# A change to a kernel

A Trainium2 kernel in raw Bass. Each change is traced through the code before it is run; then its result is given, and at the end why.

## The inputs

From the reference program:

~~~python
kernel_name = 'mk_decoder_preln_d1_seqx_r8_20c5a9'
~~~

The reference program's inputs, by name, type and shape:

~~~text
x: float32 [8, 128, 128]
ctx_1024: float32 [8, 128, 128]
L0_attn_Wq: float32 [128, 128]
L0_attn_Wk: float32 [128, 128]
L0_attn_Wv: float32 [128, 128]
L0_attn_Wo: float32 [128, 128]
L0_attn_log_c: float32 []
L0_attn_log_beta: float32 []
L0_xattn_igate_kernel: float32 [384, 4]
L0_xattn_igate_bias: float32 [4]
L0_xattn_fgate_kernel: float32 [384, 4]
L0_xattn_fgate_bias: float32 [4]
L0_xattn_outnorm_scale: float32 [128]
L0_ffn_router_w: float32 [8, 128]
L0_ffn_gate_w: float32 [8, 128, 256]
L0_ffn_gate_b: float32 [8, 256]
L0_ffn_up_w: float32 [8, 128, 256]
L0_ffn_up_b: float32 [8, 256]
L0_ffn_down_w: float32 [8, 256, 128]
L0_ffn_down_b: float32 [8, 128]
~~~

## The kernel

This version passes the check below. Parts that the changes do not touch are left out, as marked.

~~~python
import numpy as np
import concourse.bass as bass
from concourse import mybir
from contextlib import ExitStack
B, S, D = 8, 128, 128
NT = B * S
H, DH = 16, 8
XH, XD = 4, 32
E, F, FC = 8, 256, 2
CB = 4
NCH = B // CB
CT = CB * S
PB = 2
NP = B // PB
PT_ = PB * S
ACT_AT = {(13, 1): [("front", 0, 0)], (14, 2): [("front", 0, 2)], (14, 6): [("front", 0, 3)], (16, 2): [("rows", 0)],
          (17, 5): [("rows", 1), ("rows", 2), ("rows", 3)], (17, 6): [("front", 0, 4)],
          (20, 4): [("back", 0, 0), ("back", 0, 1), ("front", 1, 0), ("back", 0, 2), ("front", 1, 2)],
          (20, 5): [("front", 1, 3), ("back", 0, 6), ("front", 1, 4), ("rows", 4)],
          (21, 1): [("back", 0, 7), ("rows", 5), ("back", 0, 8), ("rows", 6), ("rows", 7)],
          (24, 2): [("back", 1, 0)], (29, 1): [("back", 1, 6)], (30, 1): [("back", 1, 7)], (31, 2): [("back", 1, 8)]}
DVE_AT = {(8, 3): [("stat", 0)], (12, 1): [("stat", 1)], (12, 4): [("stat", 2)], (13, 3): [("stat", 3)],
# ... lines 23 to 33 left out
PE_AT = {(13, 5): [("front", 0, 1)], (14, 1): [("front", 0, 2)], (14, 5): [("front", 0, 3)],
# ... lines 35 to 41 left out
POOL_BLOCKS = 2
WAIT_BIAS = 10
HALF = S // 2
NU = 2 * B
M0 = NU + 6
WS = 3
LOWS = 2 * NCH
UW = 768
SLOTS = 8
LN_EPS, ATT_EPS, HEAD_EPS = 1e-5, 1e-8, 1e-6
FAR = 1e30
C_ID = 0
C_BLK = 128
C_CM = 256
C_NSEL = 320
C_COL = C_NSEL
(K_ONE, K_C, K_G1, K_G2, K_M3, K_M36, K_EPS, K_SEPS, K_R8, K_HALF, K_1, K_HEPS, K_EPSB) = range(13)
C_IOTA = C_COL + 16
C_TOT = C_IOTA + CB * E
B_ID = 0
B_SEL = 128
B_SEL2 = B_SEL + 8
B_MASK = B_SEL2 + 2 * S
B_SLOT = B_MASK + S
B_HEAD = B_SLOT + 2
B_NSEL = B_HEAD + XH
B_TOT = B_NSEL + CB
LN_SHIFT = float(np.exp(2 * (0.693 - 0.25)))
def constants():
# ... lines 71 to 90 left out
    c[:, C_IOTA:] = np.tile(np.arange(E), CB)[None, :]
# ... lines 92 to 108 left out
def head_rows():
    p = np.arange(128)
    return (8 * (p // 32 % 2) + 2 * (p % 4) + p // 64) * DH + p // 4 % DH
def stack_rows():
    r = np.zeros((128, 4, PT_), np.float32)
    row = np.arange(128)
    r[(row // DH % SLOTS == 6) & (row % DH >= 3) & (row % DH < 6)] = 1.0
    return r.astype(mybir.dt.np(mybir.dt.bfloat16))
def decoder_layer(nc, x, ctx, ctx_t, wq_t, wk_t, wv_t, wo_t, log_c, log_beta, gates_k, gates_b,
# ... lines 118 to 121 left out
    ALU, ACT, AX = mybir.AluOpType, mybir.ActivationFunctionType, mybir.AxisListType
    es = ExitStack()
    with es:
        def sb(name, shape, dt=fp32):
            return es.enter_context(nc.sbuf_tensor(name, shape, dt))
        def over(old, shape, dt=fp32, at=0):
            n = int(np.prod(shape[1:]))
            axes = " ".join("abcd"[:len(shape) - 1])
            flat = old[0:shape[0], at:at + n]
            flat = flat if dt == fp32 else flat.bitcast(dt)
            return flat.rearrange(f"p ({axes}) -> p {axes}", **dict(zip("abcd", shape[1:])))
        def sem(name):
            return es.enter_context(nc.semaphore(name))
        q_dram = nc.dram_tensor("q_split", [NP, SLOTS, 2, 2, DH, 4, PT_], bf16, kind="Internal").ap()
        k_dram = nc.dram_tensor("k_split", [NP, SLOTS, 2, 2, DH, 4, PT_], bf16, kind="Internal").ap()
        n_dram = nc.dram_tensor("n_split", [NP, 2, 2, DH, 4, PT_], bf16, kind="Internal").ap()
# ... lines 138 to 141 left out
        headblk = cf[:, C_BLK:C_BLK + 128]
# ... lines 143 to 174 left out
        qk_sq = over(proj_mem, [128, 2, CT], at=2 * CT)
        wn = over(proj_mem, [128, 2, CT], at=4 * CT)
        r1 = over(proj_mem, [128, 2, CT], at=6 * CT)
# ... lines 178 to 181 left out
        split_mem = sb("split_mem", [128, NCH * SLOTS * CT])
        split = [split_mem[:, n * SLOTS * CT:(n + 1) * SLOTS * CT].bitcast(bf16)
                 .rearrange("p (s n t) -> p s n t", s=2, n=SLOTS) for n in range(NCH)]
# ... lines 185 to 187 left out
        sk_, sn_ = ([sb(f"{n}{k}", [128, 4, PT_], bf16) for k in range(2)] for n in ("stk", "stn"))
        sq_ = [sb(f"stq{k}", [128, 8 * PB, 2, HALF], bf16) for k in range(2)]
# ... lines 190 to 242 left out
        P1 = es.enter_context(nc.psum_tensor("P1", [128, 2, 512], fp32))
        P2 = es.enter_context(nc.psum_tensor("P2", [128, 2, 512], fp32))
        P3 = es.enter_context(nc.psum_tensor("P3", [128, 2, 512], fp32))
        PO = es.enter_context(nc.psum_tensor("PO", [128, 512], fp32))
        PM = es.enter_context(nc.psum_tensor("PM", [128, 512], fp32))
        names = ("cf_in par_in cb_in wqkv_in misc_in ctx_in exp_in stack0 out_done qsplit_done "
                 "q0_stored k0_stored n0_stored mv0_done mv1_done mv2_done r0_done xn_done tr_full xT_done v_full nrm_full hi_done "
                 "sq_done v_done wn_done split_b split_c split_done low_done par_a coef_done init_done chain_a "
                 "chain_d chain_p d2_full n1_full e2_done l1_done sqn_done wt_done lp_done ds_done pT_done "
                 "shift_done oT_done ge_done da_done sel_done prod_done dist_done nm_done o_copied o_done "
                 "x1_done gt_done causal_done nmT_full t_full pv_done oT_full wo_full g_full pre_done l1p_done "
                 "lf_done cs_full aT_done ar_full rm_done rx_done rt_full em_done enm_done ex_full dT_done cT_done hs_done hq_done hr_done lg_full "
                 "lg_done re_done rexp_done wts_done wT_full wT_done bias_full acc_done xhl_done w_ready "
# ... lines 256 to 258 left out
        sm = {n: sem(n) for n in names}
        x_in = [sem(f"x_in{c}") for c in range(NCH)]
        stored = [sem(f"stored{p}") for p in range(NP)]
        stack_in = [sem(f"stack_in{k}") for k in range(2)]
        block = es.enter_context(nc.Block())
        class At:
            def __init__(self, i, k):
                self.i, self.k = i, k
            def __add__(self, d):
                return At(self.i, self.k + d)
            def __sub__(self, d):
                return At(self.i, self.k - d)
            def there(self):
                return self.i is not None or 0 <= self.k < NU
            def n(self, more=0):
                v = self.k + more
                if self.i is None:
                    return v if v > 0 else None
                assert v > 0, "a wait on a register stays above zero"
                return self.i * 4 + v
            def batch(self, more=0):
                v = 2 * (self.k // 4) + (self.k % 2) + more
                if self.i is None:
                    return v
                assert v > 0, "a wait on a register stays above zero"
                return self.i * 2 + v
            def ends_batch(self):
                return self.k % 4 >= 2 and self.there()
        def wait(eng, name, n):
            if n is None or (isinstance(n, int) and n <= 0):
                return
            eng.wait_ge(sm[name], n)
        def pass_waits(eng):
            eng.sem_inc(sm["passed"], 1)
        def steps(step, first, last):
            for s in range(first, last + 1):
                step(At(None, s))
        def linker(eng, name):
            count = [0]
            def link(ins):
                count[0] += 1
                ins.then_inc(sm[name], 1)
                eng.wait_ge(sm[name], count[0])
            return link
        NO = {(k, c): 2 * k + c for k in range(3) for c in range(NCH)}
        MV = ("mv0_done", "mv1_done", "mv2_done")
        def chunk(t, c):
            return t[:, c * CB:(c + 1) * CB, :]
        def tok(t, c, b=None):
            return t[:, c * CT:(c + 1) * CT] if b is None else t[:, c * CT + b * S:c * CT + (b + 1) * S]
        def wide(t, *shape):
            return t.broadcast_to(list(shape))
        def load_stack(sp, bp, k, first=False):
            n = bass.ds(bp, 1)
            half = [slice(j * HALF, (j + 1) * HALF) for j in range(2)]
            if first:
                sp.wait_ge(sm["q0_stored"], 48)
            for j in range(2):
                q = q_dram[n, :, j, k].rearrange("a s d g (m t) -> (a s) d (g m) t", t=HALF)
                sp.dma_start(sq_[k][half[j], :, j, :], q).then_inc(stack_in[k], 16)
            if first:
                sp.wait_ge(sm["k0_stored"], 32)
            for j in range(2):
                sp.dma_start(sk_[k][half[j], :, :], k_dram[n, :, j, k].rearrange("a s d g t -> (a s) d (g t)")).then_inc(stack_in[k], 16)
            if first:
                sp.wait_ge(sm["n0_stored"], 16)
            for j in range(2):
                last = slice(j * HALF + HALF - DH, (j + 1) * HALF)
                sp.dma_start(sn_[k][last, :, :], n_dram[n, j, k].rearrange("a d g t -> (a d) (g t)")).then_inc(stack_in[k], 16)
        def front_banks(c):
            return (P1[:, 0, :], P1[:, 1, :]) if c == 0 else (P3[:, 0, :], P3[:, 1, :])
        def rows_bank(c):
            return PM[:, :] if c == 0 else P3[:, 0, :]
        def exp_bank(m):
            return P1[:, m % 2, :] if m < CB else P3[:, 0, :]
        def qk_bank(m):
            return P2[:, 0, :] if m < CB else PM[:, :]
        def cross_bank(m):
            return P2[:, 1, :] if m < CB else P3[:, 1, :]
        def back_banks(c):
            return (P1[:, 0, :], P1[:, 1, :]) if c == 0 else (P3[:, 0, :], P3[:, 1, :])
        def router_banks(c):
            return (PO[:, :], PO[:, :]) if c == 0 else (P3[:, 0, :], P3[:, 1, :])
        def y_bank(z, b):
            if z < 2 * E - 1:
                return PO[:, b * D:(b + 1) * D]
            return (PM[:, 0:D], P3[:, 0, 0:D], P3[:, 1, 0:D], PO[:, 0:D])[b]
        @block.sync
        def _(sp):
# ... lines 348 to 357 left out
            for k in range(2):
                sp.dma_start(sn_[k][:, :, :], stack_init).then_inc(sm["stack0"], 16)
            sp.dma_start(wo_sb[:, :], wo_t).then_inc(sm["misc_in"], 16)
            sp.dma_start(rw[:, :], router_t).then_inc(sm["misc_in"], 16)
            sp.dma_start(db[:, :], down_b).then_inc(sm["misc_in"], 16)
            sp.dma_start(gub[:, 0, :], gate_b).then_inc(sm["misc_in"], 16)
            sp.dma_start(gub[:, 1, :], up_b).then_inc(sm["misc_in"], 16)
            sp.dma_start(gb[:, :], gates_b.to_broadcast([128, 2 * XH])).then_inc(sm["misc_in"], 16)
            sp.dma_start(scale_row[:, :], norm_scale.to_broadcast([128, D])).then_inc(sm["misc_in"], 16)
            sp.dma_start(wg_raw[:, :, :], gates_k).then_inc(sm["misc_in"], 16)
            sp.dma_start(tri[:, :], const_t).then_inc(sm["misc_in"], 16)
            sp.wait_ge(sm["stack0"], 32)
            def store_slots(to, n, half, slots, done):
                cols = slice(n % 2 * PT_, (n % 2 + 1) * PT_)
                sp.dma_start(to[n, slots].rearrange("s j k d g t -> (j k d g) s t"),
                             split[n // 2][:, half, slots, cols]).then_inc(done, 16)
            def store_norms(n, done):
                cols = slice(n % 2 * PT_, (n % 2 + 1) * PT_)
                sp.dma_start(n_dram[n].rearrange("j k d g t -> (j k d g) t"), nsl[:, n // 2, cols]).then_inc(done, 16)
            def store_all(n):
                sp.wait_ge(sm["low_done"], n // 2 * 2 + 2)
                sp.wait_ge(sm["split_done"], n // 2 + 1)
                store_slots(q_dram, n, 0, slice(0, SLOTS), stored[n])
                store_slots(k_dram, n, 1, slice(0, SLOTS), stored[n])
                store_norms(n, stored[n])
            def next_stack(bp, k):
                sp.wait_ge(sm["d2_full"], bp * 4 + (2 * k - 2))
                sp.wait_ge(sm["n1_full"], bp * 4 + (2 * k - 2))
                load_stack(sp, bp, k)
            sp.wait_ge(sm["low_done"], 1)
            store_slots(q_dram, 0, 0, slice(7, 8), sm["q0_stored"])
            store_slots(q_dram, 0, 0, slice(0, 6), sm["q0_stored"])
            sp.wait_ge(sm["low_done"], 2)
            store_slots(k_dram, 0, 1, slice(0, 7), sm["k0_stored"])
            sp.wait_ge(sm["qsplit_done"], 1)
            store_slots(q_dram, 0, 0, slice(6, 7), sm["q0_stored"])
            sp.wait_ge(sm["split_done"], 1)
            store_slots(k_dram, 0, 1, slice(7, 8), sm["k0_stored"])
            store_norms(0, sm["n0_stored"])
            sp.wait_ge(sm["zeroed"], 1)
            for k in range(2):
                load_stack(sp, 0, k, first=True)
            store_all(1)
            sp.wait_ge(stored[1], 48)
            next_stack(1, 0)
            for n in range(2, NP):
                store_all(n)
            next_stack(1, 1)
# ... lines 406 to 426 left out
        def _(pool):
# ... lines 428 to 438 left out
            pool.memset(ctx1[:, :, :, XD], 1.0).then_inc(sm["init_done"], 1)
            pool.wait_ge(sm["cb_in"], 16)
            for c in range(NCH):
                pool.tensor_copy(split[c][:, 0, 7, :], cb[:, B_SLOT:B_SLOT + 1].to_broadcast([128, CT]))
                pool.tensor_copy(split[c][:, 1, 6, :], cb[:, B_SLOT + 1:B_SLOT + 2].to_broadcast([128, CT]))
            for c in range(NCH):
                for s in range(2):
                    pool.wait_ge(sm["hi_done"], 2 * c + s + 1)
                    others = split[c][:, 0, 1:3, :] if s == 0 else split[c][:, 1, 3:6:2, :]
                    pool.tensor_copy(others, split[c][:, s, s, :].unsqueeze(1).broadcast_to([128, 2, CT]))
                for s in range(2):
                    pool.wait_ge(sm["split_c"], 2 * c + s + 1)
                    first_mid, low = ((3, 5), (2, 0))[s]
                    pool.tensor_tensor(split[c][:, s, low, :], r1[:, s, :], split[c][:, s, first_mid, :],
                                       ALU.subtract).then_inc(sm["low_done"], 1)
            pool.wait_ge(sm["cf_in"], 16)
            def step(s):
# ... lines 456 to 473 left out
            def blocks(c):
                pool.wait_ge(sm["xblk_zero"], 16 * (c + 1))
                pool.wait_ge(sm["xT_done"], NO[1, c] + 1)
                for h in range(XH):
                    r = slice(h * XD, (h + 1) * XD)
                    link(pool.tensor_copy(xblk[c][r, :, h, :], tok(xT, c)[r, :].rearrange("p (b s) -> p b s", b=CB)))
                pool.sem_inc(sm["blk_done"], 1)
# ... lines 481 to 488 left out
            def prepare(z):
                w = wgu[:, z % E, :, :].rearrange("p g f -> p (g f)")
                hi = whi[z % WS][:, :, :].rearrange("p g f -> p (g f)")
                lo = wlo[z % WS][:, :, :].rearrange("p g f -> p (g f)")
                if z >= WS:
                    pool.wait_ge(sm["gu_full"], 2 * (z - WS) + 2)
                pool.tensor_copy(hi, w).then_inc(sm["whi_done"], 1)
                pool.wait_ge(sm["whi_done"], z + 1)
                pass_waits(pool)
                pool.tensor_tensor(lo, w, hi, ALU.subtract).then_inc(sm["w_ready"], 1)
            def add(z):
                pool.wait_ge(sm["y_done"], z + 1)
                if z == 0:
                    pool.wait_ge(sm["acc_done"], 1)
                wait(pool, "added", z)
                pool.tensor_tensor(chunk(acc, 0), chunk(acc, 0), yw[:, :, :], ALU.add).then_inc(sm["added"], 1)
# ... lines 505 to 511 left out
        def _(act):
            link = linker(act, "chain_a")
            A = act.activation
            act.preload_act_table_set("natural_log_exp_and_others")
            def parameters():
                act.wait_ge(sm["cf_in"], 16)
                act.wait_ge(sm["par_in"], 32)
                link(A(par_w[:, 0, :], par[:, :], ACT.Abs))
                link(A(par_w[:, 1, :], par_w[:, 0, :], ACT.Exp, scale=-1.0))
                A(par_w[:, 2, :], par_w[:, 1, :], ACT.Ln, bias=col(K_1)).then_inc(sm["par_ln"], 1)
            def rstd_start(n, var, eps, done, before, store):
                act.wait_ge(sm[before], n)
                link(A(store[0], var, ACT.Ln, bias=eps))
                A(store[1], store[0], ACT.Exp, scale=-0.5).then_inc(sm[done], 1)
            def norm_rstd(k, c):
                n = NO[k, c]
                wait(act, "xn_done", CB * (n - 1))
                rstd_start(CB * (c + 1), mv[:, n % 2, :, 1], eps_col[:, :], "r0_done", MV[k],
                           (rs[:, n % 2, 0, :], rs[:, n % 2, 1, :]))
            def evacuate_xT(n, src, dst):
                act.wait_ge(sm["tr_full"], n + 1)
                A(dst, src, ACT.Copy).then_inc(sm["xT_done"], 1)
            act.wait_ge(sm["init_done"], 1)
            norm_rstd(0, 0)
# ... lines 536 to 538 left out
            for c in range(NCH):
                wait(act, "nrm_full", 2 * c)
                for s in range(2):
                    act.wait_ge(sm["qk_full"], 2 * c + s + 1)
                    sign = 1.0 if s == 0 else -2.0
                    A(split[c][:, s, s, :], P1[:, s, :], ACT.Copy, scale=sign).then_inc(sm["hi_done"], 1)
                    A(qk_sq[:, s, :], P1[:, s, :], ACT.Square).then_inc(sm["sq_done"], 1)
                if c == 0:
                    evacuate_xT(NO[0, 1], PM[:, :], tok(xT, 1))
                act.wait_ge(sm["coef_done"], 1)
                wait(act, "split_done", c)
                for s in range(2):
                    act.wait_ge(sm["nrm_full"], 2 * c + s + 1)
                    bias = {} if s == 0 else {"bias": col(K_C)}
                    A(wn[:, s, :], P2[:, s, :], ACT.Identity, scale=coef[:, :], **bias).then_inc(sm["wn_done"], 1)
                act.wait_ge(sm["v_full"], c + 1)
                act.wait_ge(sm["init_done"], 2)
                for k in range(2):
                    va = vab[:, c * CB:(c + 1) * CB, k, 0:72].rearrange("p b (h n) -> p b h n", n=DH + 1)
                    A(va[:, :, :, 0:DH], P3[:, 0, :].rearrange("p (b k h n) -> p b k h n", b=CB, k=2, h=8)[:, :, k, :, :],
                      ACT.Copy)
                    for i in range(2):
# ... lines 561 to 567 left out
            def at(s, place):
                stages = dict(front=front, rows=rows, back=back)
                for stage, *which in ACT_AT.get((s, place), ()):
                    stages[stage](*which)
            def step(s):
# ... lines 573 to 576 left out
                def row(t, w=None):
                    r = t[:, :] if w is None else t[:, w, :]
                    return r.rearrange("p (i n) -> p i n", i=2)
# ... lines 580 to 589 left out
                if t.there():
                    wait(act, "t_full", t.n(1))
                    wait(act, "pv_done", t.n(-1))
                    if t.k == 0:
                        act.wait_ge(sm["low_done"], LOWS)
                        act.wait_ge(sm["split_done"], LOWS // 2)
                    A(row(pT, t.k % 2), P3[:, :, 0:384], ACT.Exp, scale=nbeta[:, :]).then_inc(sm["pT_done"], 1)
                x = s - 5
                if x.ends_batch():
                    act.wait_ge(sm["oT_full"], x.batch(1))
                    A(oT[:, :], PM[:, 0:128], ACT.Copy).then_inc(sm["oT_done"], 1)
                at(k_, 2)
                if u.there():
# ... lines 603 to 617 left out
                if t.there():
                    wait(act, "nmT_full", t.n(1))
                    wait(act, "t_full", t.n())
                    A(shift[0:24, :], PM[0:24, 0:64].bitcast(bf16), ACT.Copy).then_inc(sm["shift_done"], 1)
                at(k_, 6)
                if s.there():
# ... lines 624 to 627 left out
            def front(c, k):
# ... lines 629 to 632 left out
                if k == 2:
                    act.wait_ge(sm["tr_full"], n + 1)
                    A(tok(xT, c), rows_bank(c), ACT.Copy).then_inc(sm["xT_done"], 1)
                if k == 3:
                    act.wait_ge(sm["pre_done"], c + 1)
# ... lines 638 to 643 left out
            def rows(m):
                act.wait_ge(sm["ex_full"], m + 1)
                wait(act, "cT_done", m - 1)
                for h in range(XH):
                    at_ = m % CB * XH + h
                    last = A(dT[:, m % 2, h, :], exp_bank(m)[:, h * S:(h + 1) * S], ACT.Exp,
                             bias=aT[:, m // CB, at_:at_ + 1])
                last.then_inc(sm["dT_done"], 1)
            def back(c, k):
# ... lines 653 to 660 left out
                if k == 6:
                    evacuate_xT(n, back_banks(c)[0], tok(x3T, c))
                    act.wait_ge(sm["xT_done"], n + 1)
                    A(tok(xhi, c), tok(x3T, c), ACT.Copy).then_inc(sm["xhi_done"], 1)
                if k == 7:
# ... lines 666 to 671 left out
            def silu(z):
                for f in range(FC):
                    one = z % E * FC + f
                    act.wait_ge(sm["gu_full"], z * 2 + f + 1)
                    wait(act, "h_done", z * 2 + f - 1)
                    A(sil[:, f, :], (P1, P2)[f][:, 0, :], ACT.Silu, bias=gub[:, 0, one:one + 1]).then_inc(sm["sil_done"], 1)
            def scaled(z):
                act.wait_ge(sm["y_full"], z + 1)
                act.wait_ge(sm["wts_done"], 1)
                wait(act, "added", z)
                for b in range(CB):
                    last = A(yw[:, b, :], PO[:, b * D:(b + 1) * D], ACT.Copy, scale=wts[:, b, z:z + 1])
                last.then_inc(sm["y_done"], 1)
# ... lines 685 to 693 left out
        def _(dve):
            link = linker(dve, "chain_d")
            V = dve
            V.memset(sq_[0][:, :, :, :], 0.0)
            V.memset(sq_[1][:, :, :, :], 0.0).then_inc(sm["zeroed"], 1)
            def parameters():
                dve.wait_ge(sm["par_in"], 32)
                dve.wait_ge(sm["cf_in"], 16)
                link(V.tensor_scalar(par_w[:, 3, :], par[:, :], 0.0, None, ALU.max))
                dve.wait_ge(sm["par_ln"], 1)
                link(V.tensor_tensor(par_w[:, 3, :], par_w[:, 3, :], par_w[:, 2, :], ALU.add))
                V.tensor_scalar(nbeta[:, :], par_w[:, 3, 1:2], 0.5, -0.25, ALU.add, ALU.mult)
                V.scalar_tensor_tensor(coef[:, :], par_w[:, 3, 0:1], col(K_C), col(K_ONE), ALU.mult,
                                       ALU.add).then_inc(sm["coef_done"], 1)
            def refine(var, eps, r0, t, r):
                link(V.tensor_tensor(t, r0, r0, ALU.mult))
                link(V.scalar_tensor_tensor(t, var, eps, t, ALU.add, ALU.mult))
                link(V.tensor_scalar(t, t, -0.5, 1.5, ALU.mult, ALU.add))
                link(V.tensor_tensor(r, r0, t, ALU.mult))
            def inverse_root(var, eps, t, half, r):
                i32 = mybir.dt.int32
                link(V.tensor_scalar(t, var, eps, None, ALU.add))
                V.tensor_scalar(half, var, eps, -0.5, ALU.add, ALU.mult)
                link(V.tensor_scalar(r.bitcast(i32), t.bitcast(i32), 1, None, ALU.logical_shift_right))
                link(V.tensor_scalar(r.bitcast(i32), r.bitcast(i32), -1, 0x5F3759DF, ALU.mult, ALU.add))
                for _ in range(3):
                    link(V.tensor_tensor(t, r, r, ALU.mult))
                    link(V.tensor_tensor(t, t, half, ALU.mult))
                    link(V.scalar_tensor_tensor(r, t, 1.5, r, ALU.add, ALU.mult))
            def norm_stats(k, src, c):
                p = NO[k, c] % 2
                for b in range(CB):
                    last = V.bn_stats(bst[:, p, b, :], src[:, c * CB + b, :])
                link(last)
                for b in range(CB):
                    V.bn_aggr(mv[:, p, b, :], bst[:, p, b, :]).then_inc(sm[MV[k]], 1)
            def norm_rows(n, src, c):
                p = n % 2
                if n != NO[2, 1]:
                    dve.wait_ge(sm["r0_done"], n + 1)
                    refine(mv[:, p, :, 1], LN_EPS, rs[:, p, 1, :], rs[:, p, 2, :], rs[:, p, 4, :])
                wait(dve, "tr_full", n)
                for b in range(CB):
                    V.tensor_scalar(xn[:, b, :], src[:, c * CB + b, :], mv[:, p, b, 0:1], rs[:, p, 4, b:b + 1],
                                    ALU.subtract, ALU.mult).then_inc(sm["xn_done"], 1)
            for c in range(NCH):
                dve.wait_ge(x_in[c], 16)
# ... lines 741 to 744 left out
            dve.wait_ge(sm["misc_in"], 144)
            V.tensor_tensor(wg[:, :], wg_raw[:, 1, :], wg_raw[:, 2, :], ALU.add).then_inc(sm["wg_done"], 1)
            for c in range(NCH):
                for s in range(2):
                    sp_ = split[c][:, s]
                    first = sp_[:, s, :]
                    mid = sp_[:, 3:5, :] if s == 0 else sp_[:, 2:5:2, :]
                    dve.wait_ge(sm["sq_done"], 2 * c + s + 1)
                    wait(dve, "low_done", 2 * c)
                    V.scalar_tensor_tensor(r1[:, s, :], P1[:, s, :], (1.0, -2.0)[s], first, ALU.mult,
                                           ALU.subtract).then_inc(sm["split_b"], 1)
                    dve.wait_ge(sm["split_b"], 2 * c + s + 1)
                    V.tensor_copy(mid, r1[:, s, :].unsqueeze(1).broadcast_to([128, 2, CT])).then_inc(sm["split_c"], 1)
                for s in range(2):
                    dve.wait_ge(sm["wn_done"], 2 * c + s + 1)
                    link(V.scalar_tensor_tensor(w1[:, s, :], wn_top[:, s, :], col(K_G1), wn[:, s, :], ALU.mult, ALU.add))
                    link(V.scalar_tensor_tensor(w2[:, s, :], w1_top[:, s, :], col(K_G2), w1[:, s, :], ALU.mult, ALU.add))
                    if s == 0:
                        V.tensor_copy(split[c][:, 0, 6, :], w2_top[:, 0, :]).then_inc(sm["qsplit_done"], 1)
                V.tensor_scalar(split[c][:, 1, 7, :], w2_top[:, 1, :], col(K_M3), None, ALU.mult)
                V.tensor_scalar(nsl[:, c, :], w2_top[:, 1, :], col(K_M36), None, ALU.mult).then_inc(sm["split_done"], 1)
            def at(s, place):
                stages = dict(front=front, rows=rows, outs=outs, back=back, stat=stat)
                for stage, *which in DVE_AT.get((s, place), ()):
                    stages[stage](*which)
            def step(s):
                k_ = s.k
                def row(t, w):
                    return t[:, w, :].rearrange("p (i n) -> p i n", i=2)
# ... lines 774 to 799 left out
                if low.there():
# ... lines 801 to 806 left out
                    V.tensor_reduce(m[:, :, 2:4], d[:, :, 256:384].rearrange("p i (j n) -> p i j n", j=2), AX.X, ALU.min,
                                    negate=True).then_inc(sm["nm0_done"], 1)
                at(k_, 3)
                if s.there():
# ... lines 811 to 814 left out
                if t.ends_batch():
                    dve.wait_ge(sm["o_rec_done"], t.batch(1))
                    V.tensor_tensor(o_n[:, bl, :, :], o_sb[:, :, 0:DH],
                                    o_rec[:, :].unsqueeze(2).broadcast_to([128, H, DH]), ALU.mult).then_inc(sm["o_done"], 1)
                at(k_, 4)
                if low.there():
# ... lines 821 to 847 left out
            def stat(b):
                p = NO[1, b // CB] % 2
                dve.wait_ge(sm["x1_done"], b + 1)
                link(V.bn_stats(bst[:, p, b % CB, :], x1[:, b, :]))
                V.bn_aggr(mv[:, p, b % CB, :], bst[:, p, b % CB, :]).then_inc(sm["mv1_done"], 1)
            def front(c, k):
                n = NO[1, c]
                f = [gf[:, c, i, :].rearrange("p (b h) -> p b h", b=CB) for i in range(4)]
                G = front_banks(c)[1]
                if k == 1:
                    norm_rows(n, x1, c)
                if k == 3:
                    dve.wait_ge(sm["g_full"], c + 1)
                    V.tensor_tensor(gpre[:, c, :, :], G[:, 0:32].rearrange("p (b h) -> p b h", b=CB),
                                    gb[:, :].unsqueeze(1).broadcast_to([128, CB, 2 * XH]), ALU.add).then_inc(sm["pre_done"], 1)
                    dve.wait_ge(sm["pre_done"], c + 1)
                    link(V.tensor_scalar(f[1], gpre[:, c, :, XH:], 0.0, None, ALU.min))
# ... lines 865 to 871 left out
                if k == 5:
                    dve.wait_ge(sm["ar_full"], c + 1)
                    R = front_banks(c)[0][0:CB * XH, 0:S]
# ... lines 875 to 882 left out
                    V.tensor_tensor(rblk[:, :, :], tops[:, c, :].unsqueeze(1).broadcast_to(full),
                                    cb[0:80, B_HEAD:B_HEAD + XH].unsqueeze(2).broadcast_to(full), ALU.mult).then_inc(sm["rx_done"], 1)
                if k == 6:
                    dve.wait_ge(sm["rt_full"], c + 1)
                    V.tensor_tensor(gf[:, c, 3, :], G[:, 64:80], gf[:, c, 1, :], ALU.add).then_inc(sm["em_done"], 1)
            def rows(m):
                dve.wait_ge(sm["qk2_full"], m + 1)
                dve.wait_ge(sm["dT_done"], m + 1)
                wait(dve, "hh_full", m - 1)
                V.scalar_tensor_tensor(cT[:, m % 2].rearrange("p h s -> p (h s)"), qk_bank(m), XD ** -0.5,
                                       dT[:, m % 2].rearrange("p h s -> p (h s)"), ALU.mult,
                                       ALU.mult).then_inc(sm["cT_done"], 1)
            def outs(m):
                dve.wait_ge(sm["hh_full"], m + 1)
                V.tensor_copy(hs[:, m % CB, :, :],
                              cross_bank(m)[:, 0:132].rearrange("p (h n) -> p h n", h=XH)).then_inc(sm["hs_done"], 1)
            def back(c, k):
# ... lines 900 to 902 left out
                if k == 0:
                    dve.wait_ge(sm["hs_done"], CB * (c + 1))
                    link(V.tensor_reduce(hst[:, 0, :], hall[:, :, 0:XD], AX.X, ALU.add))
                    link(V.tensor_scalar(hst[:, 1, :], hst[:, 0, :], 1.0 / XD, None, ALU.mult))
                    V.tensor_tensor(hc[:, :, :], hall[:, :, 0:XD], hst[:, 1, :].unsqueeze(2).broadcast_to(full), ALU.subtract).then_inc(sm["hc_done"], 1)
                    dve.wait_ge(sm["enm_done"], c + 1)
                    link(V.scalar_tensor_tensor(hden[:, 0, :], hall[:, :, XD], -1.0, enm[:, c, :], ALU.mult, ALU.max))
# ... lines 910 to 931 left out
                if k == 4:
                    dve.wait_ge(sm["mv2_done"], CB * (c + 1))
                    inverse_root(mv[:, n % 2, :, 1], LN_EPS, rs[:, n % 2, 2, :], rs[:, n % 2, 0, :], rs[:, n % 2, 4, :])
                if k == 5:
# ... lines 936 to 939 left out
                if k == 7:
# ... lines 941 to 961 left out
                    link(V.reciprocal(rsum[:, 3, :], rsum[:, 2, :]))
                    V.tensor_tensor(chunk(wts, c), rt[:, 4, :, :], rsum[:, 3, :].unsqueeze(2).broadcast_to(all_), ALU.mult).then_inc(sm["wts_done"], 1)
                if k == 9:
                    dve.wait_ge(sm["bias_full"], c + 1)
# ... lines 966 to 969 left out
            def hidden(z):
                for f in range(FC):
                    one = z % E * FC + f
                    dve.wait_ge(sm["sil_done"], z * 2 + f + 1)
                    wait(dve, "y_full", z - 1)
                    V.scalar_tensor_tensor(hT[:, z % 2 * 2 + f, :], (P1, P2)[f][:, 1, :], gub[:, 1, one:one + 1],
                                           sil[:, f, :], ALU.add, ALU.mult).then_inc(sm["h_done"], 1)
            def weigh(z):
# ... lines 978 to 981 left out
                wait(dve, "y_done", z)
                wait(dve, "acc_done", 2 if z > WAIT_BIAS else 0)
                for b in range(CB):
                    t = c * CB + b
# ... lines 986 to 1003 left out
        def _(pe):
            def mm(out_, lhsT, rhs, start=True, stop=True, **more):
                return nc.tensor.matmul(out_, lhsT, rhs, start=start, stop=stop, **more)
            def transpose_rows(n, P):
                pe.wait_ge(sm["xn_done"], CB * (n + 1))
                for b in range(CB):
                    last = mm(P[:, b * S:(b + 1) * S], xn[:, b, :], ident, is_transpose=True)
                last.then_inc(sm["tr_full"], 1)
            pe.wait_ge(sm["cf_in"], 16)
            pe.wait_ge(sm["wqkv_in"], 48)
            others = wv_sb[:, :].rearrange("p (m q n) -> p m q n", m=4, q=2)[:, :, 1, :]
            for c in range(NCH):
                if c == 0:
                    transpose_rows(NO[0, 0], PM)
                pe.wait_ge(sm["xT_done"], NO[0, c] + 1)
                for s, w in enumerate((wq_sb, wk_sb)):
                    wait(pe, "split_b", 2 * c)
                    mm(P1[:, s, :], w[:, :], tok(xT, c)).then_inc(sm["qk_full"], 1)
                if c == 0:
                    transpose_rows(NO[0, 1], PM)
                wait(pe, "v_done", c)
                for b in range(CB):
                    mm(P3[:, 0, b * S:(b + 1) * S], tok(xT, c, b), wv_sb[:, :])
                for b in range(CB):
                    last = mm(P3[HALF:128, 1, b * 64:(b + 1) * 64], tok(xT, c, b)[:, 0:HALF], others)
                last.then_inc(sm["v_full"], 1)
                wait(pe, "wn_done", 2 * c)
                for s in range(2):
                    pe.wait_ge(sm["sq_done"], 2 * c + s + 1)
                    mm(P2[:, s, :], headblk, qk_sq[:, s, :]).then_inc(sm["nrm_full"], 1)
            def scores(u, P, right, done):
                k, bl = u.k % 4 // 2, u.k % 2
                keys = bl * S
                for g in range(4):
                    i, j = g // 2, g % 2
                    q = [sq_[k][:, (g * PB + bl) * 2 + m].rearrange("p h t -> p (h t)") for m in range(2)]
                    mm(P[:, i, j * S:(j + 1) * S], q[1], right[k][:, g, keys:keys + S])
                    last = mm(P[:, i, 2 * S + j * HALF:2 * S + (j + 1) * HALF], q[0], right[k][:, g, keys:keys + HALF])
                last.then_inc(sm[done], 1)
            def pair_count(u, each):
                m = (u.k // 4 + 1) * each
                return m if u.i is None else u.i * each + m
            def at(s, place):
                stages = dict(front=front, ex=ex, qk=qk, outs=outs, back=back)
                for stage, *which in PE_AT.get((s, place), ()):
                    stages[stage](*which)
            def step(s):
                k_ = s.k
                u = s + 1
                if u.there():
                    wait(pe, "sel_done", u.n())
                    wait(pe, "wn_done", 4)
                    wait(pe, "split_b", 4)
                    k = u.k % 4 // 2
                    pe.wait_ge(stack_in[k], pair_count(u, 96))
                    pass_waits(pe)
                    scores(u, P2, sn_, "n1_full")
                at(k_, 1)
                u = s + 2
                if u.there():
                    wait(pe, "e2_done", u.n())
                    wait(pe, "split_b", 4)
                    k = u.k % 4 // 2
                    pe.wait_ge(stack_in[k], pair_count(u, 96))
                    pass_waits(pe)
                    scores(u, P1, sk_, "d2_full")
                t = s - 5
                if t.ends_batch():
                    pe.wait_ge(sm["oT_done"], t.batch(1))
                    mm(PM[:, 0:128], oT[:, :], wo_sb[:, :]).then_inc(sm["wo_full"], 1)
                at(k_, 2)
                t = s - 3
# ... lines 1076 to 1110 left out
                if t.there():
                    wait(pe, "nm_done", t.n(1))
                    wait(pe, "shift_done", t.n())
                    if s.k == 14:
                        pe.wait_ge(sm["xT_done"], NO[1, 0] + 1)
                    x_ = s - 5
                    if x_.ends_batch():
                        wait(pe, "x1_done", x_.batch(1))
                    mm(PM[0:24, 0:64].bitcast(bf16), nm_top[:, t.k % 2, :], ident_b,
                       is_transpose=True).then_inc(sm["nmT_full"], 1)
                at(k_, 4)
                t = s - 2
# ... lines 1123 to 1137 left out
                if t.ends_batch():
# ... lines 1139 to 1142 left out
                    if t.k % 4 == 3:
                        pe.wait_ge(sm["x1_done"], t.batch())
                    mm(PM[:, 0:128], o_n[:, t.k % 2, :, :].rearrange("p h n -> p (h n)"), ident, is_transpose=True).then_inc(sm["oT_full"], 1)
                at(k_, 6)
            pe.wait_ge(sm["init_done"], 2)
# ... lines 1148 to 1150 left out
            def front(c, k):
                Z, G = front_banks(c)
# ... lines 1153 to 1156 left out
                if k == 2:
                    pe.wait_ge(sm["ctx_in"], 32)
                    pe.wait_ge(sm["xT_done"], NO[1, c] + 1)
                    pe.wait_ge(sm["e2_done"] if c == 0 else sm["pT_done"], NU)
                    for b in range(CB):
                        cols = slice(b * 2 * XH, (b + 1) * 2 * XH)
# ... lines 1163 to 1168 left out
                if k == 4:
                    pe.wait_ge(sm["aT_done"], c + 1)
                    mm(Z[0:CB * XH, 0:S], aT[:, c, :], ident, is_transpose=True).then_inc(sm["ar_full"], 1)
                if k == 5:
                    pe.wait_ge(sm["rm_done"], c + 1)
# ... lines 1174 to 1189 left out
            def qk(m):
                c, b = m // CB, m % CB
                if b == 0:
                    pe.wait_ge(sm["blk_done"], c + 1)
                    if c == 0:
                        pe.wait_ge(sm["sel_done"], NU)
                    else:
                        pe.wait_ge(sm["x1_done"], B)
                wait(pe, "cT_done", m)
                mm(qk_bank(m), tok(ctxT, c, b), xblk[c][:, b].rearrange("p h s -> p (h s)")).then_inc(sm["qk2_full"], 1)
            def outs(m):
                if m == 0:
                    pe.wait_ge(sm["par_a"], 1)
                if m == CB:
                    pe.wait_ge(sm["em_done"], 2)
                pe.wait_ge(sm["cT_done"], m + 1)
                wait(pe, "hs_done", m)
                for h in range(XH):
                    last = mm(cross_bank(m)[:, h * 33:(h + 1) * 33], cT[:, m % 2, h, :], ctx1[:, m, h, :])
                last.then_inc(sm["hh_full"], 1)
            def back(c, k):
                T, U = back_banks(c)
                W, V = router_banks(c)
# ... lines 1213 to 1233 left out
            def gate_up(z):
# ... lines 1235 to 1243 left out
                for f in range(FC):
                    wait(pe, "h_done", z * 2 + f - 1)
                    P = (P1, P2)[f]
# ... lines 1247 to 1279 left out
def kernel(**inputs):
# ... lines 1281 to 1304 left out
    args = [nc.dram_tensor(n, v.shape, mybir.dt.from_np(v.dtype), kind="ExternalInput").ap() for n, v in arrays.items()]
    out = nc.dram_tensor("out", (B, S, D), mybir.dt.float32, kind="ExternalOutput").ap()
# ... lines 1307 to 1310 left out
~~~

## The check

Each version is built for the chip and then run in the instruction-level simulator with its race detector on. The run must end, and the outputs must be finite and agree with the reference within bounds. A version can fail by a data race, a semaphore race, a deadlock, NaN or inf, wrong values, a read of memory that it has not written, or a refusal by the build. The simulator fills memory that was never written with NaN and refuses most reads of bytes that still belong to an earlier tile. The race detector takes semaphore waits and drains, with what follows from them, as order. Queue order serves between TensorE's matmuls and transposes, except in the row-tile case below; on another engine it does not order a compute instruction's write after an earlier compute instruction's read, whatever the distance. It also counts as data races, when nothing orders them, two engines on one PSUM bank and 32-partition quadrant, reads included; two matmuls from different row tiles of one tiling mode into one bank and quadrant; and two Pool instructions in which different Q7 cores both read or both write the same 16 partitions, the cores being counted from each operand's start partition. A wait on an engine's compute instruction covers its earlier compute instructions. Most reads of SBUF or PSUM bytes last written under another tensor's name are refused, padding included.

## Change 1, to the kernel above

~~~diff
--- before.py
+++ after.py
@@ -246,7 +246,7 @@
         PO = es.enter_context(nc.psum_tensor("PO", [128, 512], fp32))
         PM = es.enter_context(nc.psum_tensor("PM", [128, 512], fp32))
         names = ("cf_in par_in cb_in wqkv_in misc_in ctx_in exp_in stack0 out_done qsplit_done "
-                 "q0_stored k0_stored n0_stored mv0_done mv1_done mv2_done r0_done xn_done tr_full xT_done v_full nrm_full hi_done "
+                 "q0_stored k0_stored n0_stored mv0_done mv1_done mv2_done r0_done xn_done tr_full xT_done v_full nrm_full hi_done repeated "
                  "sq_done v_done wn_done split_b split_c split_done low_done par_a coef_done init_done chain_a "
                  "chain_d chain_p d2_full n1_full e2_done l1_done sqn_done wt_done lp_done ds_done pT_done "
                  "shift_done oT_done ge_done da_done sel_done prod_done dist_done nm_done o_copied o_done "
@@ -308,23 +308,20 @@
             return t[:, c * CT:(c + 1) * CT] if b is None else t[:, c * CT + b * S:c * CT + (b + 1) * S]
         def wide(t, *shape):
             return t.broadcast_to(list(shape))
-        def load_stack(sp, bp, k, first=False):
-            n = bass.ds(bp, 1)
-            half = [slice(j * HALF, (j + 1) * HALF) for j in range(2)]
-            if first:
-                sp.wait_ge(sm["q0_stored"], 48)
+        half = [slice(j * HALF, (j + 1) * HALF) for j in range(2)]
+        def load_queries(dma, bp, k):
             for j in range(2):
-                q = q_dram[n, :, j, k].rearrange("a s d g (m t) -> (a s) d (g m) t", t=HALF)
-                sp.dma_start(sq_[k][half[j], :, j, :], q).then_inc(stack_in[k], 16)
-            if first:
-                sp.wait_ge(sm["k0_stored"], 32)
+                q = q_dram[bass.ds(bp, 1), :, j, k].rearrange("a s d g (m t) -> (a s) d (g m) t", t=HALF)
+                dma.dma_start(sq_[k][half[j], :, j, :], q).then_inc(stack_in[k], 16)
+        def load_keys(dma, bp, k):
             for j in range(2):
-                sp.dma_start(sk_[k][half[j], :, :], k_dram[n, :, j, k].rearrange("a s d g t -> (a s) d (g t)")).then_inc(stack_in[k], 16)
-            if first:
-                sp.wait_ge(sm["n0_stored"], 16)
+                keys = k_dram[bass.ds(bp, 1), :, j, k].rearrange("a s d g t -> (a s) d (g t)")
+                dma.dma_start(sk_[k][half[j], :, :], keys).then_inc(stack_in[k], 16)
+        def load_norms(dma, bp, k):
             for j in range(2):
                 last = slice(j * HALF + HALF - DH, (j + 1) * HALF)
-                sp.dma_start(sn_[k][last, :, :], n_dram[n, j, k].rearrange("a d g t -> (a d) (g t)")).then_inc(stack_in[k], 16)
+                norms = n_dram[bass.ds(bp, 1), j, k].rearrange("a d g t -> (a d) (g t)")
+                dma.dma_start(sn_[k][last, :, :], norms).then_inc(stack_in[k], 16)
         def front_banks(c):
             return (P1[:, 0, :], P1[:, 1, :]) if c == 0 else (P3[:, 0, :], P3[:, 1, :])
         def rows_bank(c):
@@ -367,6 +364,19 @@
             sp.dma_start(wg_raw[:, :, :], gates_k).then_inc(sm["misc_in"], 16)
             sp.dma_start(tri[:, :], const_t).then_inc(sm["misc_in"], 16)
             sp.wait_ge(sm["stack0"], 32)
+            def repeat(c, half, slots, of):
+                many = len(range(SLOTS)[slots])
+                sp.dma_start(split[c][:, half, slots, :],
+                             split[c][:, half, of, :].unsqueeze(1).broadcast_to([128, many, CT])).then_inc(sm["repeated"], 16)
+            def repeat_parts(c):
+                sp.wait_ge(sm["hi_done"], 2 * c + 1)
+                repeat(c, 0, slice(1, 3), 0)
+                sp.wait_ge(sm["hi_done"], 2 * c + 2)
+                repeat(c, 1, slice(3, 6, 2), 1)
+                sp.wait_ge(sm["split_c"], 2 * c + 1)
+                repeat(c, 0, slice(4, 5), 3)
+                sp.wait_ge(sm["split_c"], 2 * c + 2)
+                repeat(c, 1, slice(4, 5), 2)
             def store_slots(to, n, half, slots, done):
                 cols = slice(n % 2 * PT_, (n % 2 + 1) * PT_)
                 sp.dma_start(to[n, slots].rearrange("s j k d g t -> (j k d g) s t"),
@@ -376,6 +386,7 @@
                 sp.dma_start(n_dram[n].rearrange("j k d g t -> (j k d g) t"), nsl[:, n // 2, cols]).then_inc(done, 16)
             def store_all(n):
                 sp.wait_ge(sm["low_done"], n // 2 * 2 + 2)
+                sp.wait_ge(sm["repeated"], 64 * (n // 2 + 1))
                 sp.wait_ge(sm["split_done"], n // 2 + 1)
                 store_slots(q_dram, n, 0, slice(0, SLOTS), stored[n])
                 store_slots(k_dram, n, 1, slice(0, SLOTS), stored[n])
@@ -383,11 +394,14 @@
             def next_stack(bp, k):
                 sp.wait_ge(sm["d2_full"], bp * 4 + (2 * k - 2))
                 sp.wait_ge(sm["n1_full"], bp * 4 + (2 * k - 2))
-                load_stack(sp, bp, k)
-            sp.wait_ge(sm["low_done"], 1)
+                load_queries(sp, bp, k)
+                load_keys(sp, bp, k)
+                load_norms(sp, bp, k)
+            repeat_parts(0)
+            sp.wait_ge(sm["low_done"], 2)
             store_slots(q_dram, 0, 0, slice(7, 8), sm["q0_stored"])
+            sp.wait_ge(sm["repeated"], 64)
             store_slots(q_dram, 0, 0, slice(0, 6), sm["q0_stored"])
-            sp.wait_ge(sm["low_done"], 2)
             store_slots(k_dram, 0, 1, slice(0, 7), sm["k0_stored"])
             sp.wait_ge(sm["qsplit_done"], 1)
             store_slots(q_dram, 0, 0, slice(6, 7), sm["q0_stored"])
@@ -395,8 +409,14 @@
             store_slots(k_dram, 0, 1, slice(7, 8), sm["k0_stored"])
             store_norms(0, sm["n0_stored"])
             sp.wait_ge(sm["zeroed"], 1)
-            for k in range(2):
-                load_stack(sp, 0, k, first=True)
+            sp.wait_ge(sm["q0_stored"], 48)
+            load_queries(sp, 0, 0)
+            load_queries(sp, 0, 1)
+            sp.wait_ge(sm["k0_stored"], 32)
+            load_keys(sp, 0, 1)
+            sp.wait_ge(sm["n0_stored"], 16)
+            load_norms(sp, 0, 1)
+            repeat_parts(1)
             store_all(1)
             sp.wait_ge(stored[1], 48)
             next_stack(1, 0)
@@ -442,10 +462,6 @@
                 pool.tensor_copy(split[c][:, 0, 7, :], cb[:, B_SLOT:B_SLOT + 1].to_broadcast([128, CT]))
                 pool.tensor_copy(split[c][:, 1, 6, :], cb[:, B_SLOT + 1:B_SLOT + 2].to_broadcast([128, CT]))
             for c in range(NCH):
-                for s in range(2):
-                    pool.wait_ge(sm["hi_done"], 2 * c + s + 1)
-                    others = split[c][:, 0, 1:3, :] if s == 0 else split[c][:, 1, 3:6:2, :]
-                    pool.tensor_copy(others, split[c][:, s, s, :].unsqueeze(1).broadcast_to([128, 2, CT]))
                 for s in range(2):
                     pool.wait_ge(sm["split_c"], 2 * c + s + 1)
                     first_mid, low = ((3, 5), (2, 0))[s]
@@ -551,6 +567,12 @@
                     act.wait_ge(sm["nrm_full"], 2 * c + s + 1)
                     bias = {} if s == 0 else {"bias": col(K_C)}
                     A(wn[:, s, :], P2[:, s, :], ACT.Identity, scale=coef[:, :], **bias).then_inc(sm["wn_done"], 1)
+                if c == 1:
+                    act.wait_ge(sm["stack0"], 32)
+                    act.wait_ge(sm["k0_stored"], 32)
+                    load_keys(act, 0, 0)
+                    act.wait_ge(sm["n0_stored"], 16)
+                    load_norms(act, 0, 0)
                 act.wait_ge(sm["v_full"], c + 1)
                 act.wait_ge(sm["init_done"], 2)
                 for k in range(2):
@@ -748,13 +770,13 @@
                 for s in range(2):
                     sp_ = split[c][:, s]
                     first = sp_[:, s, :]
-                    mid = sp_[:, 3:5, :] if s == 0 else sp_[:, 2:5:2, :]
+                    mid = sp_[:, 3 - s, :]
                     dve.wait_ge(sm["sq_done"], 2 * c + s + 1)
                     wait(dve, "low_done", 2 * c)
                     V.scalar_tensor_tensor(r1[:, s, :], P1[:, s, :], (1.0, -2.0)[s], first, ALU.mult,
                                            ALU.subtract).then_inc(sm["split_b"], 1)
                     dve.wait_ge(sm["split_b"], 2 * c + s + 1)
-                    V.tensor_copy(mid, r1[:, s, :].unsqueeze(1).broadcast_to([128, 2, CT])).then_inc(sm["split_c"], 1)
+                    V.tensor_copy(mid, r1[:, s, :]).then_inc(sm["split_c"], 1)
                 for s in range(2):
                     dve.wait_ge(sm["wn_done"], 2 * c + s + 1)
                     link(V.scalar_tensor_tensor(w1[:, s, :], wn_top[:, s, :], col(K_G1), wn[:, s, :], ALU.mult, ALU.add))
@@ -1019,18 +1041,18 @@
                 for s, w in enumerate((wq_sb, wk_sb)):
                     wait(pe, "split_b", 2 * c)
                     mm(P1[:, s, :], w[:, :], tok(xT, c)).then_inc(sm["qk_full"], 1)
-                if c == 0:
-                    transpose_rows(NO[0, 1], PM)
+                wait(pe, "wn_done", 2 * c)
+                for s in range(2):
+                    pe.wait_ge(sm["sq_done"], 2 * c + s + 1)
+                    mm(P2[:, s, :], headblk, qk_sq[:, s, :]).then_inc(sm["nrm_full"], 1)
+                    if c == 0 and s == 0:
+                        transpose_rows(NO[0, 1], PM)
                 wait(pe, "v_done", c)
                 for b in range(CB):
                     mm(P3[:, 0, b * S:(b + 1) * S], tok(xT, c, b), wv_sb[:, :])
                 for b in range(CB):
                     last = mm(P3[HALF:128, 1, b * 64:(b + 1) * 64], tok(xT, c, b)[:, 0:HALF], others)
                 last.then_inc(sm["v_full"], 1)
-                wait(pe, "wn_done", 2 * c)
-                for s in range(2):
-                    pe.wait_ge(sm["sq_done"], 2 * c + s + 1)
-                    mm(P2[:, s, :], headblk, qk_sq[:, s, :]).then_inc(sm["nrm_full"], 1)
             def scores(u, P, right, done):
                 k, bl = u.k % 4 // 2, u.k % 2
                 keys = bl * S
~~~

### Trace

1. The hunks in order.
 - Names: adds semaphore `repeated`.
 - Helpers: `load_stack` becomes `load_queries`, `load_keys` and `load_norms`. They take an issuing engine and contain no waits. They touch `sq_`, `sk_`, `sn_`, `stack_in[k]`.
 - SP: `repeat` and `repeat_parts` are SBUF-to-SBUF DMAs inside `split[c]`.
 - SP: `store_all` gains a wait on `repeated`.
 - SP: `next_stack` calls the three helpers. The waits around the first stores change, the first loads are reordered, and keys and norms of stack 0 leave SP.
 - Pool: drops the `hi_done` copies.
 - ACT: issues `load_keys(act, 0, 0)` and `load_norms(act, 0, 0)` at c=1.
 - DVE: `mid` is one slot instead of two.
 - PE: the norm matmuls into P2 move before the V matmuls into P3. The second transpose into PM moves between the norm matmuls.

2. Are all eight slots of each half still written? For q (half 0):
 - slot 0 by ACT, `split[c][:, s, s, :]` with s=0;
 - slots 1, 2 by `repeat(c, 0, slice(1, 3), 0)`;
 - slot 3 by DVE, `sp_[:, 3 - s, :]`;
 - slot 4 by `repeat(c, 0, slice(4, 5), 3)`;
 - slot 5 by Pool's low, slot 6 by `w2_top`, slot 7 by `cb`.

 For k (half 1):
 - slot 1 by ACT; slots 3, 5 by `slice(3, 6, 2)` from 1;
 - slot 2 by DVE (3-1); slot 4 by repeat from 2;
 - slot 0 by Pool's low, slot 6 by `cb`, slot 7 by K_M3.

 The old code put q mid in 3, 4 and k mid in 2, 4 (`2:5:2`), with k copies of hi in 3, 5. The values match slot for slot. Pool still reads `first_mid` 3 and 2, the slots DVE writes directly.

3. Shapes: `many = len(range(SLOTS)[slots])` gives 2, 2, 1, 1. The destination is [128, many, 512] bf16 and the source is `unsqueeze(1).broadcast_to([128, many, CT])`, the same shape. The dtype is the same on both sides, so there is no cast on the SP queue. A source may repeat in a DMA; the Trainium skill (DMA page) forbids only a destination that names an element twice. Dim 0 carries the partitions. The operands are legal.

4. Does each repeat read finished bytes? Slot 0 and slot 1 are read after `hi_done` 2c+1 and 2c+2, incremented by ACT's copy itself. Slots 3 and 2 are read after `split_c` 2c+1 and 2c+2, incremented by DVE's copy. Nobody writes those source slots again before the stores. The destinations 1, 2, 4 and 3, 5, 4 are touched by no other writer before the stores now: Pool's copy is gone and DVE's second slot is gone. The DMA to 3 and 5 and the DMA to 4 interleave but share no bytes. Each chunk has its own `split[c]`, so chunk 1 does not overwrite chunk 0.

5. Does `repeated` count safely? `repeat_parts(0)` gives 4 × 16 = 64. SP waits for 64 before issuing any DMA of `repeat_parts(1)`, so 64 can only mean the first four have landed. `store_all(1)` waits for 64·(0+1) = 64 after `repeat_parts(1)` was issued; could chunk 1's increments meet that wait? SP had already seen 64 from chunk 0, so that wait adds nothing and depends on nothing. `store_all(2)` and `store_all(3)` wait for 128, the sum of all eight.

6. First stores on SP. Slot 7 of q waits for `low_done` 2, which covers Pool's earlier constant copies. Slots 0 to 5 go after `repeated` 64: slot 0 by `hi_done` 1, slot 3 by `split_c` 1, slot 5 by `low_done`. Keys 0 to 6 use the same waits. Slot 6 of q waits for `qsplit_done`; slot 7 of k waits for `split_done` 1. The totals are q0 3×16 = 48, k0 2×16 = 32, n0 16, matching the later waits. Every byte is ordered.

7. Stack 0 loads. On SP `zeroed` and `q0_stored` 48 precede `load_queries` for both k. For k=1 the waits `k0_stored` 32 and `n0_stored` 16 precede keys and norms. On ACT, `k0_stored` 32 precedes `load_keys` and `n0_stored` 16 precedes `load_norms`. Does `sn_[0]` conflict with the `stack_init` DMA that wrote all its partitions? `act.wait_ge(sm["stack0"], 32)` orders ACT's writes at 56:64 and 120:128 after both. `sk_[0]` gets both halves, so it is fully written.

8. `stack_in[0]` now takes increments from two queues: 2×16 on SP, 4×16 on ACT, 96 in all. PE waits for `pair_count(u, 96)`, 96 for the first pair. Could the second round's increments arrive before that? `next_stack(1, 0)` waits for `d2_full` and `n1_full` at 4-2 = 2, and PE produces those only after its wait on 96. The same chain orders the rewrite of `sk_[0]` after ACT's DMA writes and PE's reads.

9. Can ACT's new waits close a cycle? At c=1 ACT stops on `k0_stored` 32 after the chunk 1 `wn` pair. SP needs for that: `hi_done` 2, `split_c` 2, `low_done` 2, `qsplit_done` 1 and `split_done` 1. All come from chunk 0, whose ACT part (`wn_done` 2) is already behind ACT. SP's own waits before these stores ask for nothing of chunk 1. Then `repeat_parts(1)` needs `hi_done` 4, issued by ACT before its stop, and `split_c` 4, which needs `sq_done` 4 and `low_done` 2. No cycle.

10. PE order, chunk 0: Q/K matmuls, norm s=0 after `sq_done` 1, transpose after `xn_done` 8, norm s=1 after `sq_done` 2, then V. ACT does hi and square for both s before `evacuate_xT(NO[0, 1]...)` waits for `tr_full` 2; `nrm_full` comes after. The `xn` rows need `r0_done` 2, presumably from the unprinted lines 536 to 538; ACT's order of that against the loop is unchanged. PM was emptied before: PE waited for `xT_done` 1 before its Q/K matmuls. No deadlock.

11. PE order, chunk 1: P2 is rewritten after `wn_done` 2, so ACT's reads of both banks are over. `qk_sq` is rewritten by ACT after `nrm_full` 2. P3 is rewritten after `v_done` 1, given by ACT in chunk 0. P1 is rewritten after `split_b` 2, with ACT's reads covered by the earlier `sq_done` waits. The moved V matmuls share no bank with the norms.

12. Does a removed ordering matter? `nrm_full` and `wn_done` used to imply that V had finished. The readers of V wait for `v_full`; ACT, which later rewrites xT, waits for `v_full` 2 itself. A reuse of xT or `wv_sb` by another engine on `wn_done` alone would sit in unprinted lines; the printed stages wait for later PE work. Pool's lost `hi_done` wait is implied by `split_c`, since DVE waits for `sq_done`, which follows hi on ACT.

13. Reuse of `split_mem` after the stores: `stored[n]` and the q0/k0/n0 waits follow `repeated`, so a completed store also means completed repeats of that chunk. The step code of ACT waits for `low_done` and `split_done` before writing `pT`; neither covered the stores before, so that wait concerns `r1` and its neighbours. The overlay lines are partly left out and are not guessed at.

14. Weighing: no fault found in the printed lines. The riskiest new access is ACT's DMA into `sk_[0]` and `sn_[0]`, closed by `act.wait_ge(sm["k0_stored"], 32)`, the `stack0` and `n0_stored` waits, and PE's wait for 96. The remaining doubt is an unseen overlay that leaned on V preceding the norms. A pass is expected.

Verdict before the run: it passes the check (chance of passing: 83 in 100).

### Result

The version passed the check. It also gave the right result on a Trainium2 chip.

## Why change 1 passed

A near version failed with a data race:

~~~text
RaceCondition: Single-core race (core 0)
READ(split_mem) without proper synchronization with prior op WRITE(split_mem) which is Pool instruction #16, but this READ is only synchronized with Pool instructions through #5. The current op is SDMA packets on HWDGE queue of SP (qSPDynamicHW) engines 0,1,2,3,4,5,6,7,8,9,10,11,12,13,14,15 (#24 on engine 0).
Prior Instruction I-220 :  PL TensorCopy wait:S[cb_in]>=16 out=[dt.bfloat16@split_mem_set+3584:[[16384, 128], [1, 512]]] in=[dt.bfloat16@cb_set+520:[[530, 128], [0, 512]]] 
[cut]
~~~

From that version to this one:

~~~diff
--- before.py
+++ after.py
@@ -399,6 +399,6 @@
                 load_norms(sp, bp, k)
             repeat_parts(0)
+            sp.wait_ge(sm["low_done"], 2)
             store_slots(q_dram, 0, 0, slice(7, 8), sm["q0_stored"])
-            sp.wait_ge(sm["low_done"], 2)
             sp.wait_ge(sm["repeated"], 64)
             store_slots(q_dram, 0, 0, slice(0, 6), sm["q0_stored"])
~~~

The easiest place to break is the first store, `store_slots(q_dram, 0, 0, slice(7, 8), sm["q0_stored"])`. Slot 7 of the q half is filled by Pool's `pool.tensor_copy(split[c][:, 0, 7, :], ...)`, which increments no semaphore. SP can learn of it only from a later Pool increment, and the first one after it is `low_done`. The line `sp.wait_ge(sm["low_done"], 2)` ahead of the store supplies that.

The near version had the wait after the store. `repeat_parts(0)` waits only on `hi_done` (ACT) and `split_c` (DVE), so nothing carried Pool's copies to SP. The message names the pair: the write is I-220, a TensorCopy at `split_mem_set+3584`, and 3584 = 7 × 512 is slot 7 of chunk 0; the read is an SDMA packet issued from SP. It states that SP was synchronized with Pool only through #5, while the write is #16.

The deciding rule is the check's: a wait on an engine's compute instruction covers its earlier compute instructions, and here without such a wait the read races. In the kernel before the change, `sp.wait_ge(sm["low_done"], 1)` before the same store gave this cover.

The other slots hold as well: `repeated` 64 covers slots 1, 2 and 4 of q and 3, 4 and 5 of k before their stores. The near version on a chip: not run.

The trace in hindsight. The forecast was right. Step 6 decided it: "Slot 7 of q waits for `low_done` 2, which covers Pool's earlier constant copies" is the line whose displacement raced. 

Recounted: 4 × 16 = 64 per chunk and 128 for both; `stack_in[0]` 32 + 64 = 96; `next_stack(1, 0)` waits for 2; `q0_stored` 48.

Step 14 names ACT's DMA into `sk_[0]` and `sn_[0]` as the riskiest access; the near run puts the exposed spot at slot 7. Steps 10, 12 and 13 leaned on left-out lines: the second `r0_done`, other users of xT, and the overlay of `pT`. The simulator pass settles those doubts for the check: no race or deadlock arose there.

To carry over. When waits are reordered around a DMA store, list every writer of the stored slots, including copies that increment no semaphore, and check that each is still ordered before the store: by a wait on that writer itself, for a compute instruction by a wait on a later compute instruction of its engine, or by what else follows from waits and drains.
